# A change to a kernel

A Trainium2 kernel in raw Bass. Each change is traced through the code before it is run; then its result is given, and at the end why.

## The inputs

From the reference program:

~~~python
kernel_name = 'mk_gnn_resnorm_d4_gnn_r32_f0f7fb'
~~~

The reference program's inputs, by name, type and shape:

~~~text
x: float32 [3125, 64]
src: int32 [103125]
dst: int32 [103125]
edge_attr_3: float32 [103125, 3]
edge_attr_32: float32 [103125, 32]
edge_attr_64: float32 [103125, 64]
edge_weight: float32 [103125]
L0_gnn_w_proj: float32 [4, 64, 64]
L0_gnn_radial_score: float32 [4, 64]
L0_gnn_tangential_score: float32 [4, 64]
L0_gnn_radial_distance_scale: float32 []
L0_gnn_w_out: float32 [64, 64]
L1_gnn_w_l: float32 [3, 64, 64]
L1_gnn_b_l: float32 [3, 64]
L1_gnn_w_r: float32 [3, 64, 64]
L1_gnn_gamma: float32 [3, 64]
L1_gnn_beta: float32 [3, 64]
L1_gnn_w_res: float32 [64, 64]
L1_gnn_b_res: float32 [64]
L1_gnn_w_fc: float32 [64, 64]
L1_gnn_b_fc: float32 [64]
L2_gnn_WQ: float32 [64, 64]
L2_gnn_bQ: float32 [64]
L2_gnn_WK: float32 [64, 64]
L2_gnn_bK: float32 [64]
L2_gnn_WV: float32 [64, 64]
L2_gnn_bV: float32 [64]
L2_gnn_WO: float32 [64, 64]
L2_gnn_bO: float32 [64]
L2_gnn_We1: float32 [32, 32]
L2_gnn_be1: float32 [32]
L2_gnn_We2: float32 [32, 8]
L2_gnn_be2: float32 [8]
~~~

## The kernel

This version passes the check below. Parts that the changes do not touch are left out, as marked.

~~~python
import concourse.bass as bass
from concourse import mybir
from contextlib import ExitStack, contextmanager
F32 = mybir.dt.float32
BF16 = mybir.dt.bfloat16
F16 = mybir.dt.float16
I32 = mybir.dt.int32
ALU = mybir.AluOpType
ACT = mybir.ActivationFunctionType
AX = mybir.AxisListType.X
RMAX = bass.bass_isa.ReduceOp.max
P = 128
N, E, F = 3125, 103125, 64
NW = 25
NP = NW * P
FULLW, RESTW = N // P, N % P
H0, H2, DK = 4, 8, 8
# ... lines 18 to 20 left out
TAN = PAIR + 1
ED = 32
U = 5
TILES = -(-E // P)
TAIL0 = TILES * P - E
G = 3
TURN = 2 * G
TT = TILES + TURN
CH = -(-TT // P)
HW = 2 * NW
Q, QN = 4, 16
# ... lines 32 to 34 left out
TURN_BIT, TILE_BIT = 15, 10
# ... lines 36 to 42 left out
BANK = 512
class Phase:
# ... lines 45 to 50 left out
        done = self.ctx.__exit__(*a)
# ... lines 52 to 55 left out
    def sb(self, name, shape, dt=F32):
        return self.ctx.enter_context(self.nc.sbuf_tensor(f"{self.name}_{name}", shape, dt))
    def ps(self, name, shape, dt=F32):
        return self.ctx.enter_context(self.nc.psum_tensor(f"{self.name}_{name}", shape, dt))
    def sem(self, name):
        self.sems.append(self.nc.alloc_semaphore(f"{self.name}_{name}"))
        return self.sems[-1]
class Borrowed(Phase):
    def __init__(self, nc, name, flat, start=0):
        super().__init__(nc, name)
        self.flat, self.at = flat, start
    def sb(self, name, shape, dt=F32):
# ... lines 68 to 82 left out
    def __init__(self, eng, sem, base=0):
        self.eng, self.sem, self.n, self.base = eng, sem, 0, base
# ... lines 85 to 91 left out
_IDENT = {}
def node_linear(nc, ph, tag, src, weights, fin, fout, bias, dst, scale=None):
# ... lines 94 to 103 left out
            def _(pool):
                with pool.Fori(0, NW // U) as i:
                    pool.wait_ge(s_turned_ps, i + 1)
                    pool.tensor_copy(staged[:, :, :], src[:, bass.ds(i * U, U), 0:fin]).then_inc(s_staged, 1)
# ... lines 108 to 123 left out
            def _(act):
                act.sem_inc(s_turned, 1)
                act.sem_inc(s_out_ps, 1)
                with act.Fori(0, NW // U) as i:
                    act.wait_ge(s_turned_ps, i + 2)
                    act.wait_ge(s_out_ps, i + 1)
                    act.copy(turned[0:fin, :, :], turned_ps[0:fin, 0:U, :]).then_inc(s_turned, 1)
# ... lines 131 to 159 left out
def by_node(rows):
    return rows.rearrange("(w p) f -> p w f", p=P)
def build(nc, a, out):
    with Phase(nc, "all") as whole:
        sb, sem = whole.sb, whole.sem
# ... lines 165 to 168 left out
        table_q = dram("table_q", [NP, F])
# ... lines 170 to 181 left out
        flat = counts[:, :, :].rearrange("p b d -> p (b d)")
# ... lines 183 to 187 left out
        most = sb("most", [P, H0 * H2])
        def in_range(v, lo, hi, why):
            return nc.s_assert_within(v, lo, hi, skip_runtime_bounds_check_because=why)
        def least(eng, v, top):
            r = eng.alloc_register()
            eng.reg_alu(r, eng.to_reg(v), top, ALU.min)
            return in_range(eng.snap(r), 0, top, "the smaller of two")
        def is_less(eng, a, b):
            r = eng.alloc_register()
            eng.reg_alu(r, eng.to_reg(a), eng.to_reg(b), ALU.is_lt)
            return in_range(eng.snap(r), 0, 1, "a comparison")
        def at_once(eng, *values):
            for v in values:
                eng.to_reg(v)
# ... lines 202 to 207 left out
        def loop_windows(eng, body, before=None, after=None, again=None):
# ... lines 209 to 227 left out
                def _(sp):
                    if there:
                        sp.dma_start(spilled, flat).then_inc(s, 16)
                    else:
                        sp.dma_start(flat, spilled).then_inc(s, 16)
                    sp.wait_ge(s, 16)
            nc.all_engine_barrier()
        def node_iota(ph):
            iota = ph.sb("iota", [P, P])
# ... lines 237 to 240 left out
                def _(pool):
                    pool.iota(iota[:, :], [[1, P]], base=0, channel_multiplier=0,
                              allow_small_or_imprecise_dtypes=True).then_inc(s, 1)
                    pool.iota(starts[:, :], [[P, NW]], base=0, channel_multiplier=0,
                              allow_small_or_imprecise_dtypes=True).then_inc(s, 1)
                    pool.wait_ge(s, 2)
# ... lines 247 to 253 left out
                def _(sp):
                    sp.dma_start(src_i[:, :], src_kept).then_inc(s, 16)
                    sp.dma_start(dst_f[:, :], dst_kept).then_inc(s, 16)
                    sp.wait_ge(s, 32)
# ... lines 258 to 265 left out
            into = ph.sb(tag + "into", [P, P])
# ... lines 267 to 332 left out
            into = ph.sb(tag + "into", [P, P])
# ... lines 334 to 341 left out
                def match(dve, w, t, s, n):
                    dve.tensor_scalar(rel[:, :], dst_f[:, bass.ds(t, 1)],
                                      starts[:, bass.ds(w, 1)], None, ALU.subtract).then_inc(s, 1)
                    dve.wait_ge(s, n)
                    dve.tensor_scalar(into[:, :], iota[:, :], rel[:, 0:1], None, ALU.is_equal).then_inc(s, 1)
                    dve.wait_ge(s, n + 1)
# ... lines 348 to 385 left out
        with Phase(nc, "first") as first:
            src_i = first.sb("src_i", [P, TT], I32)
            dst_f = first.sb("dst_f", [P, TT])
# ... lines 389 to 572 left out
                        def _(act):
                            act.wait_ge(s_turned, 1)
                            act.copy(src_i[:, :], turn_ps[:, 0, 0:TT]).then_inc(s_copied, 1)
                            act.copy(dst_f[:, :], turn_ps[:, 1, 0:TT]).then_inc(s_copied, 1)
                            act.copy(lens[:, :], turn_ps[:, 2, 0:TT]).then_inc(s_copied, 1)
# ... lines 578 to 585 left out
                spread = ph.sb("spread", [P, A0 + 1])
# ... lines 587 to 589 left out
                s_ld, s_ch, s_less, s_exp, s_rows = (ph.sem(n) for n in ("s_ld", "s_ch", "s_less", "s_exp", "s_rows"))
# ... lines 591 to 624 left out
                    def _(pool):
                        pool.wait_ge(s_top, 1)
                        pool.partition_all_reduce(top_all[:, :, :].rearrange("p a n -> p (a n)"),
                                                  top[:, :, :].rearrange("p a n -> p (a n)"), P, RMAX).then_inc(s_all, 1)
# ... lines 629 to 651 left out
                    def _(act):
                        act.wait_ge(s_less, 2)
                        act.activation(factor_r[:, :, :], logits[:, :, 0:H0], ACT.Exp).then_inc(s_exp, 1)
                        act.activation(factor_t[:, :, :], logits[:, :, H0:A0], ACT.Exp).then_inc(s_exp, 1)
                        act.activation(weight[:, :], lens[:, :], ACT.Exp).then_inc(s_exp, 1)
            with Phase(nc, "edges0") as ph:
# ... lines 658 to 660 left out
                nodes = ph.sb("nodes", [P, P])
# ... lines 662 to 689 left out
                s_seen_dve, s_most_all = ph.sem("s_seen_dve"), ph.sem("s_most_all")
# ... lines 691 to 723 left out
                with nc.Block() as block:
# ... lines 725 to 857 left out
                    def _(act):
# ... lines 859 to 880 left out
                        with act.Fori(0, NW) as w:
                            for side in range(2):
                                hw = act.snap(2 * w + side)
                                cum, end = turn_range(act, bass.ds(hw, 1))
# ... lines 885 to 909 left out
        with Phase(nc, "heads") as first:
            mean = first.sb("mean", [P, NW, F])
            w_out = first.sb("w_out", [F, F])
            with Phase(nc, "heads0") as ph:
# ... lines 914 to 929 left out
                    ph.sem(n) for n in ("s_ld", "s_ch", "s_cast", "s_rest", "s_zero", "s_x"))
# ... lines 931 to 945 left out
                    def _(pool):
                        pool.memset(minus_half[:, :], -0.5)
                        pool.tensor_copy(ident16[:, :], ident[:, :])
                    @block.vector
                    def _(dve):
                        dve.memset(x[:, NW - 1, :], 0.0).then_inc(s_zero, 1)
                        dve.memset(msg[:, :, :], 0.0).then_inc(s_zero, 1)
                        dve.memset(msg_t[:, :], 0.0).then_inc(s_zero, 1)
                        dve.wait_ge(s_ld, 80)
                for k in range(2):
# ... lines 956 to 958 left out
                    s_part, s_cast, s_seen = ph.sem(f"s_part{k}"), ph.sem(f"s_cast{k}"), ph.sem(f"s_seen{k}")
                    s_rads = (s_rad, s_rad2)
                    with nc.Block() as block:
# ... lines 962 to 1042 left out
                        def _(pe):
# ... lines 1044 to 1048 left out
                            def turn(w):
                                pe.wait_ge(s_msg, w + 1)
                                if w:
                                    pe.wait_ge(s_turned_sb, w)
                                nc.tensor.transpose(msg_ps[:, :], msg[:, w % 2, :], ident[:, :]).then_inc(s_turned, 1)
                            for w in range(NW):
                                if w >= U:
                                    pe.wait_ge(s_tan, w - U + 1)
                                for c in range(NW):
                                    if w == 0 and c % U == 0:
                                        pe.wait_ge(s_cast, 3 * (c // U) + 3)
                                    last = nc.tensor.matmul(tan_ps[:, w % U, 0:3 * TAN], counts[:, c, w * P:(w + 1) * P],
# ... lines 1061 to 1072 left out
                    def _(pool):
                        pool.wait_ge(s_deg, 1)
                        pool.partition_all_reduce(deg_top[:, 1:2], deg_top[:, 0:1], P, RMAX).then_inc(s_deg_all, 1)
# ... lines 1076 to 1084 left out
            def exact_first_layer():
                with Borrowed(nc, "exact0", flat) as ph:
                    counts_to_dram(ph, True)
                    tables, iotas = edge_tables(ph), node_iota(ph)
                    src_i, dst_f = tables
# ... lines 1090 to 1098 left out
                    s_ld, s_idx, s_seen, s_rows, s_used, s_ch, s_neg, s_zero = (
                        ph.sem(n) for n in ("s_ld", "s_idx", "s_seen", "s_rows", "s_used", "s_ch", "s_neg", "s_zero"))
                    s_exp, s_ch2, s_ch3 = ph.sem("s_exp"), ph.sem("s_ch2"), ph.sem("s_ch3")
                    with nc.Block() as block:
                        @block.sync
                        def _(sp):
                            sp.wait_ge(s_zero, 1)
                            with nc.allow_non_contiguous_dma("single edges"):
# ... lines 1107 to 1109 left out
                                sp.dma_start(lens[:, TILES - 1:TILES],
                                             a["edge_weight"][E - P:E].rearrange("(p t) -> p t", t=1)).then_inc(s_ld, 16)
# ... lines 1112 to 1116 left out
                        def _(pool):
                            pool.sem_inc(s_used, 1)
                            with pool.Fori(0, TILES) as t:
                                pool.wait_ge(s_used, t + 1)
                                pool.sem_inc(s_seen, 1)
                                pool.tensor_copy(idx[:, :], src_i[:, bass.ds(t, 1)]).then_inc(s_idx, 1)
                                pool.wait_ge(s_idx, t + 1)
                                pool.sem_inc(s_seen, 1)
# ... lines 1125 to 1127 left out
                        def _(dve):
# ... lines 1129 to 1136 left out
                            with dve.Fori(0, TILES) as t:
                                dve.wait_ge(s_rows, 16 * (t + 1))
                                of = score[:, bass.ds(t, 1), :].squeeze(1)
                                dve.tensor_tensor(of, of, row[:, :], ALU.add).then_inc(s_used, 1)
# ... lines 1141 to 1143 left out
                        def _(dve):
                            dve.tensor_scalar(score[:, :, :], score[:, :, :], 0.0, None, ALU.min).then_inc(s_neg, 1)
                        @block.scalar
                        def _(act):
                            act.wait_ge(s_neg, 1)
                            act.activation(score[:, :, :], score[:, :, :], ACT.Exp).then_inc(s_exp, 1)
# ... lines 1150 to 1173 left out
                        def _(dve):
                            dve.tensor_tensor(mean[:, :, :], mean[:, :, :], part_mean[:, :, :], ALU.add).then_inc(s_ch3, 1)
                            dve.wait_ge(s_ch3, 1)
# ... lines 1177 to 1190 left out
                    def _(dve):
                        step = Chain(dve, s_ch2)
                        step(dve.tensor_tensor(tmp[:, :, :], mean[:, :, :], mean[:, :, :], ALU.is_equal))
                        step(dve.memset(y[:, :, :], 0.0))
                        step(dve.copy_predicated(y[:, :, :], tmp[:, :, :].bitcast(I32), mean[:, :, :]))
                        step(dve.tensor_scalar(mean[:, :, :], y[:, :, :], 3.4028234e38, -3.4028234e38, ALU.min, ALU.max))
# ... lines 1197 to 1200 left out
                    def _(pool):
                        norm.on_gpsimd(pool)
                    @block.vector
                    def _(dve):
                        step = Chain(dve, s_ch3)
                        step(dve.scalar_tensor_tensor(y[:, :, :], x[:, :, :], 2.0, y[:, :, :], ALU.mult, ALU.add))
                        norm.on_vector(step, dve, y[:, :, :], x[:, :, :], tmp[:, :, :])
        def dense_sum(tag, parts, dst):
            with Phase(nc, tag) as ph:
                sum_ps = ph.ps("sum_ps", [P, U, BANK])
                s_sum, s_out = ph.sem("s_sum"), ph.sem("s_out")
                with nc.Block() as block:
                    @block.tensor
                    def _(pe):
                        for w in range(NW):
                            if w >= U:
                                pe.wait_ge(s_out, w - U + 1)
                            for c in range(NW):
                                last = nc.tensor.matmul(sum_ps[:, w % U, 0:3 * F], counts[:, c, w * P:(w + 1) * P],
                                                        parts[:, c, :, :].rearrange("p k f -> p (k f)"),
                                                        start=(c == 0), stop=(c == NW - 1))
                            last.then_inc(s_sum, 1)
                    @block.vector
                    def _(dve):
                        for w in range(NW):
                            dve.wait_ge(s_sum, w + 1)
                            dve.tensor_reduce(dst[:, w, 0:F], sum_ps[:, w % U, 0:3 * F].rearrange("p (k f) -> p f k", k=3),
                                              AX, ALU.add).then_inc(s_out, 1)
        def sum_by_edge(tag, h, dst):
            with nc.If(nc.values_load(flags[0:1, 1:2], min_val=0, max_val=1) > 0):
                nc.all_engine_barrier()
                with Borrowed(nc, tag, flat) as ph:
                    tables, iotas = edge_tables(ph), node_iota(ph)
                    s_st = ph.sem("s_st")
                    with nc.Block() as block:
                        @block.sync
                        def _(sp):
                            with nc.allow_non_contiguous_dma("table rows"):
                                sp.dma_start(by_node(table_h), h).then_inc(s_st, 16)
# ... lines 1240 to 1245 stand in the diff
        def split3(step, dve, parts, rest, src):
            step(dve.tensor_copy(parts[:, :, 0, :], src))
# ... lines 1248 to 1251 left out
        with Phase(nc, "rounds") as ph:
# ... lines 1253 to 1260 left out
            s_ld = ph.sem("s_ld")
            with nc.Block() as block:
                @block.scalar
                def _(act):
# ... lines 1265 to 1269 left out
                    for n, name in enumerate(("L1_gnn_b_l", "L1_gnn_gamma", "L1_gnn_beta")):
# ... lines 1271 to 1284 left out
            for r in range(3):
# ... lines 1286 to 1290 left out
                    def _(dve):
                        step = Chain(dve, s_ch)
                        step(dve.tensor_tensor(cat[:, :, 0:F], cat[:, :, 0:F], over(inv_deg[:, :], F), ALU.mult))
# ... lines 1294 to 1296 left out
                with nc.Block() as block:
                    @block.gpsimd
                    def _(pool):
                        norm.on_gpsimd(pool)
# ... lines 1301 to 1314 left out
                with nc.Block() as block:
                    @block.vector
                    def _(dve):
                        step = Chain(dve, s_ch)
                        step(dve.tensor_tensor(h_in, y[:, :, :], residual, ALU.add))
                        if r < 2:
                            split3(step, dve, parts, y[:, :, :], h_in)
# ... lines 1322 to 1324 left out
            with nc.Block() as block:
                @block.gpsimd
                def _(pool):
                    norm.on_gpsimd(pool)
                @block.vector
                def _(dve):
                    step = Chain(dve, s_ch)
# ... lines 1332 to 1338 stand in the diff
            lift = layer.sb("lift", [P, H2])
            with Phase(nc, "kvq") as ph:
                kv = ph.sb("kv", [P, NW, 2 * F])
# ... lines 1342 to 1349 left out
                with nc.Block() as block:
                    @block.sync
                    def _(sp):
                        sp.dma_start(b2[:, :], a["L2_gnn_be2"].partition_broadcast(P)).then_inc(s_w, 16)
                        for n, name in enumerate("QKVO"):
                            sp.dma_start(w_sq[:, n, :], a["L2_gnn_W" + name]).then_inc(s_w, 16)
                            sp.dma_start(b_sq[:, n, :], a["L2_gnn_b" + name].partition_broadcast(P)).then_inc(s_w, 16)
                        sp.wait_ge(s_w, 144)
                node_linear(nc, None, "q", x, w_sq[:, 0, :], F, F, b_sq[:, 0, :], q)
                node_linear(nc, None, "kv", x, w_sq[:, 1:3, :].rearrange("p a f -> p (a f)"), F, 2 * F,
                            b_sq[:, 1:3, :].rearrange("p a f -> p (a f)"), kv)
                s_st, s_ch, s_top, s_all, s_half = (ph.sem(n) for n in ("s_st", "s_ch", "s_top", "s_all", "s_half"))
                s_bound, s_root = ph.sem("s_bound"), ph.sem("s_root")
                with nc.Block() as block:
                    @block.sync
                    def _(sp):
                        with nc.allow_non_contiguous_dma("table rows"):
                            sp.dma_start(by_node(table_kv), kv[:, :, :]).then_inc(s_st, 16)
                        sp.wait_ge(s_st, 16)
# ... lines 1369 to 1374 left out
                        pool.wait_ge(s_bound, 1)
                        pool.tensor_tensor(bound[:, :], bound[:, :], half[:, :], ALU.pow).then_inc(s_root, 1)
# ... lines 1377 to 1384 stand in the diff
                        dve.tensor_reduce(top[:, 2 * H2:3 * H2], most[:, :].rearrange("p (j h) -> p h j", h=H2), AX,
                                          ALU.max).then_inc(s_top, 1)
# ... lines 1387 to 1392 left out
            def attend(tag, clamped):
                with Phase(nc, tag) as ph:
                    src_i = ph.sb("src_i", [P, TT], I32)
# ... lines 1396 to 1401 stand in the diff
                    into = ph.sb("into", [P, 2, G, P])
                    ahead = ph.sb("ahead", [P, 2, G, P], BF16)
                    into_t = ph.sb("into_t", [P, 2, G, P])
                    prod = ph.sb("prod", [P, 2, G, H2 * (DK + 1)])
                    score = ph.sb("score", [P, 2, G * H2])
                    values = ph.sb("values", [P, 2, G, 2 * F + H2])
                    sums = ph.sb("sums", [P, F])
# ... lines 1409 to 1416 stand in the diff
                    s_seen_dve = ph.sem("s_seen_dve")
                    s_rows = [ph.sem(f"s_rows{g}") for g in range(4)]
                    s_eas = [ph.sem(f"s_ea{h}") for h in range(2)]
                    s_biases = [ph.sem(f"s_bias{g}") for g in range(4)]
                    SC = 2 if clamped else 1
                    def of_window(eng, w):
                        hw, why = eng.snap(2 * w), "pairs of turns"
                        cum, _ = turn_range(eng, bass.ds(hw, 1))
                        _, end = turn_range(eng, bass.ds(hw + 1, 1))
                        return (in_range(eng.snap(cum >> 1), 0, NW * TILES, why), in_range(eng.snap(end >> 1), 1, NW * TILES, why), hw)
# ... lines 1427 to 1433 stand in the diff
                                for g in range(4):
                                    pool.wait_ge(s_idx, 4 * i + g + 1)
                                    pool.wait_ge(s_m, 4 * i + g + 1)
                                    pool.sem_inc(s_seen, 1)
# ... lines 1438 to 1442 left out
                        def _(sp):
                            sp.dma_start(src_i[:, :], src_kept).then_inc(s_ld, 16)
                            sp.dma_start(dst_f[:, :], dst_kept).then_inc(s_ld, 16)
                            with sp.Fori(0, NW) as w:
                                cum, end, hw = of_window(sp, w)
                                rlo = sp.snap(load_word(sp, 2, bass.ds(hw, 1)) >> TILE_BIT)
                                with sp.Fori(cum, end) as v:
                                    for g in range(4):
# ... lines 1451 to 1456 stand in the diff
                                        with nc.allow_non_contiguous_dma("rows"):
                                            sp.dma_start(bias[:, g], bias_kept[bass.ds(first_row, G * P), :].rearrange("(t p) h -> p t h", p=P)
# ... lines 1459 to 1466 stand in the diff
                        def _(dve):
# ... lines 1468 to 1496 stand in the diff
                                dve.tensor_tensor(nine[:, :, :, DK], bias[:, g], lift[:, :].unsqueeze(1).broadcast_to([P, G, H2]),
                                                  ALU.add).then_inc(s_prod, 1)
# ... lines 1499 to 1503 left out
                            def weigh(v, g):
                                h, mine = g % 2, rows[:, g * G:(g + 1) * G, F:2 * F]
                                dve.wait_ge(s_exp, 4 * v + g + 1)
                                dve.tensor_tensor(values[:, h, :, 0:F].rearrange("p j (h d) -> p j h d", d=DK),
                                                  mine.rearrange("p j (h d) -> p j h d", d=DK),
                                                  values[:, h, :, F:F + H2].unsqueeze(3).broadcast_to([P, G, H2, DK]),
                                                  ALU.mult).then_inc(s_m, 1)
                            start_lo = in_range(dve.snap(load_word(dve, 2, slice(0, 1)) >> TILE_BIT), 0, TILES, "first tile")
# ... lines 1512 to 1539 stand in the diff
                            act.sem_inc(s_free, 1)
                            act.sem_inc(s_sum_st, 16)
# ... lines 1542 to 1560 stand in the diff
                                act.copy(sums[:, :], acc[:, F + H2:2 * F + H2]).then_inc(s_free, 1)
                                act.wait_ge(s_free, w + 2)
                                act.dma_start(edge_sum[bass.ds(w, 1)].squeeze(0), sums[:, :]).then_inc(s_sum_st, 16)
                            act.wait_ge(s_sum_st, 16 * NW + 16)
                        @block.tensor
# ... lines 1566 to 1594 stand in the diff
                                            last = nc.tensor.matmul(acc[:, 0:2 * F + H2], into[:, h, j, :], values[:, h, j, :],
                                                                    start=False, stop=True, skip_group_check=True)
                                        last.then_inc(s_half, 1)
            def exact_shift():
                with Borrowed(nc, "exact2", flat) as ph:
                    counts_to_dram(ph, True)
                    tables, iotas = edge_tables(ph), node_iota(ph)
                    src_i, dst_f = tables
# ... lines 1603 to 1609 left out
                    s_st, s_dst, s_idx, s_seen, s_k, s_q, s_used, s_steps, s_ld = (
                        ph.sem(n) for n in ("s_st", "s_dst", "s_idx", "s_seen", "s_k", "s_q", "s_used", "s_steps", "s_ld"))
                    with nc.Block() as block:
# ... lines 1613 to 1619 stand in the diff
                                                 ).then_inc(s_ld, 16)
                            sp.wait_ge(s_st, 16)
                            sp.wait_ge(s_ld, 64)
                        @block.gpsimd
                        def _(pool):
                            pool.sem_inc(s_used, 1)
                            pool.wait_ge(s_dst, 1)
                            pool.wait_ge(s_st, 16)
                            with pool.Fori(0, TILES) as t:
                                pool.wait_ge(s_used, t + 1)
                                pool.sem_inc(s_seen, 1)
                                pool.tensor_copy(idx[:, 0:1], src_i[:, bass.ds(t, 1)])
                                pool.tensor_copy(idx[:, 1:2], dst_in[:, bass.ds(t, 1)]).then_inc(s_idx, 1)
                                pool.wait_ge(s_idx, t + 1)
                                pool.sem_inc(s_seen, 1)
                                pool.indirect_dma_start(k_row[:, :], None, table_kv,
                                                        bass.IndirectOffsetOnAxis(ap=idx[:, 0:1], axis=0)).then_inc(s_k, 16)
                                pool.indirect_dma_start(q_row[:, :], None, table_q,
                                                        bass.IndirectOffsetOnAxis(ap=idx[:, 1:2], axis=0)).then_inc(s_q, 16)
                        @block.vector
                        def _(dve):
                            dve.tensor_scalar(dst_in[:, :], dst_f[:, :], 0.0, None, ALU.max).then_inc(s_dst, 1)
                            dve.wait_ge(s_ld, 64)
                            with dve.Fori(0, TILES) as t:
                                n = 2 * t
                                dve.wait_ge(s_k, 16 * (t + 1))
                                dve.wait_ge(s_q, 16 * (t + 1))
                                of = score[:, bass.ds(t, 1), :].squeeze(1)
                                dve.tensor_tensor(prod[:, :], k_row[:, 0:F], q_row[:, :], ALU.mult).then_inc(s_steps, 1)
                                dve.wait_ge(s_steps, n + 1)
                                dve.tensor_reduce(of, prod[:, :].rearrange("p (h d) -> p h d", d=DK), AX, ALU.add).then_inc(s_steps, 1)
                                dve.wait_ge(s_steps, n + 2)
                                dve.tensor_tensor(of, of, bias[:, bass.ds(t, 1), :].squeeze(1), ALU.add).then_inc(s_used, 1)
                    subtract_largest(ph, "largest2", score, bias, dst_f, iotas)
                    s_new, s_zero = ph.sem("s_new"), ph.sem("s_zero")
                    with nc.Block() as block:
                        @block.vector
                        def _(dve):
                            dve.memset(lift[:, :], 0.0).then_inc(s_zero, 1)
                        @block.sync
                        def _(sp):
                            with nc.allow_non_contiguous_dma("rows"):
                                for t0 in range(0, TT, TT // 4):
                                    sp.dma_start(bias_kept[BATCH + t0 * P:BATCH + (t0 + TT // 4) * P, :].rearrange("(t p) h -> p t h", p=P),
                                                 bias[:, t0:t0 + TT // 4, :]).then_inc(s_new, 16)
                            sp.wait_ge(s_new, 64)
# ... lines 1666 to 1674 left out
                    def _(pool):
                        pool.wait_ge(s_low, 1)
                        pool.partition_all_reduce(low[:, 1:2], low[:, 0:1], P, RMAX).then_inc(s_all, 1)
# ... lines 1678 to 1711 left out
                    def _(pool):
                        norm.on_gpsimd(pool)
                    @block.vector
                    def _(dve):
                        step = Chain(dve, s_ch2)
                        step(dve.tensor_tensor(y[:, :, :], y[:, :, :], x[:, :, :], ALU.add))
                        norm.on_vector(step, dve, y[:, :, :], x[:, :, :], tmp[:, :, :])
        with Phase(nc, "last") as ph:
# ... lines 1720 to 1726 left out
                def _(sp):
                    with nc.allow_non_contiguous_dma("rows"):
                        sp.dma_start(sums[:, :, :], edge_sum.rearrange("w p f -> p w f")).then_inc(s_ct, 16)
                    sp.wait_ge(s_ct, 16)
                @block.vector
                def _(dve):
                    step = Chain(dve, s_ch)
                    split3(step, dve, parts, y[:, :, :], x[:, :, :])
# ... lines 1735 to 1738 left out
            with nc.Block() as block:
                @block.gpsimd
                def _(pool):
                    norm.on_gpsimd(pool)
# ... lines 1743 to 1752 left out
                def _(sp):
                    sp.wait_ge(s_res, 1)
                    with nc.allow_non_contiguous_dma("rows"):
                        sp.dma_start(by_node(out[0:FULLW * P]), x[:, 0:FULLW, :]).then_inc(s_out, 16)
                        sp.dma_start(out[FULLW * P:N], x[0:RESTW, FULLW, :]).then_inc(s_out, 16)
                    sp.wait_ge(s_out, 32)
# ... lines 1759 to 1776 left out
~~~

## The check

Each version is built for the chip and then run in the instruction-level simulator with its race detector on. The run must end, and the outputs must be finite and agree with the reference within bounds. A version can fail by a data race, a semaphore race, a deadlock, NaN or inf, wrong values, a read of memory that it has not written, or a refusal by the build. The simulator fills memory that was never written with NaN and refuses most reads of bytes that still belong to an earlier tile.

## Change 1, to the kernel above

~~~diff
--- before.py
+++ after.py
@@ -1240,6 +1240,12 @@
                             sp.wait_ge(s_st, 16)
                     nc.all_engine_barrier()
                     edge_sums(ph, tag + "_sums", table_h, None, dst, tables, iotas)
+                    s_wiped = ph.sem("s_wiped")
+                    with nc.Block() as block:
+                        @block.vector
+                        def _(dve):
+                            dve.memset(flat[:, 0:ph.at], 0.0).then_inc(s_wiped, 1)
+                            dve.wait_ge(s_wiped, 1)
                 nc.all_engine_barrier()
             nc.end_ifs()
             nc.all_engine_barrier()
@@ -1332,7 +1338,7 @@
                     step(dve.tensor_tensor(y[:, :, :], y[:, :, :], x[:, :, :], ALU.add))
                     norm.on_vector(step, dve, y[:, :, :], x[:, :, :], cat[:, :, 0:F])
         with Phase(nc, "attention") as layer:
-            q = layer.sb("q", [P, NW, F])
+            q = layer.sb("q", [P, NW + 1, F])
             attn = layer.sb("attn", [P, NW, F + H2])
             w_sq = layer.sb("w_sq", [F, 4, F])
             b_sq = layer.sb("b_sq", [P, 4, F])
@@ -1377,8 +1383,9 @@
                     @block.vector
                     def _(dve):
                         step = Chain(dve, s_ch)
-                        step(dve.tensor_scalar(q[:, :, :], q[:, :, :], float(DK) ** -0.5, None, ALU.mult))
-                        for n, of in enumerate((q[:, :, :], kv[:, :, 0:F])):
+                        step(dve.memset(q[:, NW, :], 0.0))
+                        step(dve.tensor_scalar(q[:, 0:NW, :], q[:, 0:NW, :], float(DK) ** -0.5, None, ALU.mult))
+                        for n, of in enumerate((q[:, 0:NW, :], kv[:, :, 0:F])):
                             step(dve.tensor_tensor(sq[:, :, :], of, of, ALU.mult))
                             step(dve.tensor_reduce(norms[:, :, :], sq[:, :, :].rearrange("p w (h d) -> p w h d", d=DK), AX, ALU.add))
                             step(dve.tensor_reduce(top[:, n * H2:(n + 1) * H2], norms[:, :, :].rearrange("p w h -> p h w"), AX, ALU.max))
@@ -1396,6 +1403,7 @@
                     dst_f = ph.sb("dst_f", [P, TT])
                     zeros = ph.sb("zeros", [P, 2 * F + H2])
                     nodes = ph.sb("nodes", [P, P])
+                    starts = ph.sb("starts", [P, NW + 1])
                     idx = ph.sb("idx", [P, 4 * G], I32)
                     rows = ph.sb("rows", [P, 4 * G, 2 * F])
                     bias = ph.sb("bias", [P, 4, G, H2])
@@ -1409,8 +1417,8 @@
                     t_ps = ph.ps("t_ps", [P, 2, 2 * BANK], BF16)
                     q_ps = ph.ps("q_ps", [P, 2, BANK])
                     acc = ph.ps("acc", [P, BANK])
-                    s_ld, s_init, s_nodes, s_idx, s_seen, s_ea = (
-                        ph.sem(n) for n in ("s_ld", "s_init", "s_nodes", "s_idx", "s_seen", "s_ea_go"))
+                    s_ld, s_init, s_idx, s_seen, s_ea = (
+                        ph.sem(n) for n in ("s_ld", "s_init", "s_idx", "s_seen", "s_ea_go"))
                     s_into, s_ahead, s_t, s_tc, s_q, s_prod, s_score, s_exp, s_m, s_half, s_free, s_sum_st = (
                         ph.sem(n) for n in ("s_into", "s_ahead", "s_turned_ps", "s_turned", "s_query", "s_prod", "s_score",
                                             "s_exp", "s_weighted", "s_half_done", "s_acc_free", "s_sums_stored"))
@@ -1427,7 +1435,9 @@
                     with nc.Block() as block:
                         @block.gpsimd
                         def _(pool):
-                            pool.iota(nodes[:, :], [[1, P]], base=-P, channel_multiplier=0,
+                            pool.iota(nodes[:, :], [[1, P]], base=0, channel_multiplier=0,
+                                      allow_small_or_imprecise_dtypes=True).then_inc(s_init, 1)
+                            pool.iota(starts[:, :], [[P, NW + 1]], base=0, channel_multiplier=0,
                                       allow_small_or_imprecise_dtypes=True).then_inc(s_init, 1)
                             pairs = in_range(load_word(pool, 0, slice(HW, HW + 1)), 1, NW * TILES, "half of all turns")
                             with pool.Fori(0, pairs) as i:
@@ -1451,6 +1461,8 @@
                                         if g % 2 == 0:
                                             base = least(sp, sp.snap(rlo + 2 * TURN * (v - cum) + g * G), TILES)
                                         h, tile = g % 2, base + (g % 2) * G
+                                        firsts = [least(sp, sp.snap((tile + j) * P), E - P) for j in range(G)]
+                                        at_once(sp, *firsts)
                                         sp.wait_ge(s_prod, 4 * v + g + 1)
                                         sp.sem_inc(s_ea, 1)
                                         first_row = in_range(sp.snap(tile * P + BATCH), 0, BATCH + (TT - G) * P, "rows of three tiles")
@@ -1459,8 +1471,7 @@
                                                          ).then_inc(s_biases[g], 16)
                                         sp.wait_ge(s_half, 4 * v + g + 1)
                                         sp.sem_inc(s_ea, 1)
-                                        for j in range(G):
-                                            e0 = least(sp, sp.snap((tile + j) * P), E - P)
+                                        for j, e0 in enumerate(firsts):
                                             sp.dma_start(values[:, h, j, F + H2:2 * F + H2],
                                                          a["edge_attr_64"][bass.ds(e0, P), :]).then_inc(s_eas[h], 16)
                         @block.vector
@@ -1468,29 +1479,30 @@
                             dve.memset(zeros[:, :], 0.0).then_inc(s_init, 1)
                             dve.sem_inc(s_m, 4)
                             dve.sem_inc(s_prod, 4)
-                            dve.sem_inc(s_into, 1)
                             dve.wait_ge(s_ld, 32)
-                            dve.wait_ge(s_init, 2)
+                            dve.wait_ge(s_init, 3)
                             def next_idx(base, g):
                                 dve.tensor_copy(idx[:, g * G:(g + 1) * G], src_i[:, bass.ds(base + (g % 2) * G, G)]).then_inc(s_idx, 1)
-                            def match(base, v, g):
+                            def match_ahead(w, base, v, g):
                                 h, k = g % 2, 4 * v + g
                                 dve.wait_ge(s_t, k + 1)
                                 for j in range(G):
-                                    last = dve.tensor_scalar(ahead[:, h, j, :], nodes[:, :], dst_f[:, bass.ds(base + h * G + j, 1)],
-                                                             None, ALU.is_equal)
+                                    last = dve.tensor_scalar(ahead[:, h, j, :], nodes[:, :], starts[:, bass.ds(w, 1)],
+                                                             dst_f[:, bass.ds(base + h * G + j, 1)], ALU.add, ALU.is_equal)
                                 last.then_inc(s_ahead, 1)
+                            def match_into(w, base, v, g):
+                                h, k = g % 2, 4 * v + g
                                 dve.wait_ge(s_half, k + 1)
                                 for j in range(G):
-                                    last = dve.tensor_scalar(into[:, h, j, :], nodes[:, :], dst_f[:, bass.ds(base + h * G + j, 1)],
-                                                             None, ALU.is_equal)
+                                    last = dve.tensor_scalar(into[:, h, j, :], nodes[:, :], starts[:, bass.ds(w, 1)],
+                                                             dst_f[:, bass.ds(base + h * G + j, 1)], ALU.add, ALU.is_equal)
                                 last.then_inc(s_into, 1)
                             def scores(base_next, v, g):
                                 h, k, mine = g % 2, 4 * v + g, rows[:, g * G:(g + 1) * G, 0:F]
                                 nine = prod[:, h].rearrange("p j (h d) -> p j h d", d=DK + 1)
                                 dve.wait_ge(s_rows[g], 16 * G * (v + 1))
                                 next_idx(base_next, g)
-                                dve.wait_ge(s_q, k + 1)
+                                dve.wait_ge(s_q, k + 3)
                                 dve.tensor_tensor(nine[:, :, :, 0:DK], mine.rearrange("p j (h d) -> p j h d", d=DK),
                                                   q_ps[:, h, 0:G * F].rearrange("p (j h d) -> p j h d", d=DK, h=H2), ALU.mult)
                                 dve.wait_ge(s_biases[g], 16 * (v + 1))
@@ -1512,28 +1524,31 @@
                             start_on = least(dve, dve.snap(start_lo + TURN), TILES)
                             for g in range(4):
                                 next_idx(start_on if g > 1 else start_lo, g)
+                            for g in range(2):
+                                match_ahead(0, start_lo, 0, g)
+                            match_into(0, start_lo, 0, 0)
                             with dve.Fori(0, NW) as w:
                                 cum, end, hw = of_window(dve, w)
                                 rlo = dve.snap(load_word(dve, 2, bass.ds(hw, 1)) >> TILE_BIT)
                                 rlo_next = dve.snap(load_word(dve, 2, bass.ds(hw + 2, 1)) >> TILE_BIT)
-                                dve.wait_ge(s_into, 4 * cum + 1)
-                                dve.sem_inc(s_seen_dve, 1)
-                                dve.tensor_scalar(nodes[:, :], nodes[:, :], float(P), None, ALU.add).then_inc(s_nodes, 1)
-                                dve.wait_ge(s_nodes, w + 1)
-                                dve.sem_inc(s_seen_dve, 1)
                                 with dve.Fori(cum, end) as v:
                                     done = dve.snap(rlo + 2 * TURN * (v - cum))
                                     bases = [least(dve, done, TILES), least(dve, dve.snap(done + TURN), TILES)]
-                                    left = in_range(dve.snap(end - v - 2 + (1 << TURN_BIT)), 0, 1 << (TURN_BIT + 1), "turns left")
-                                    ended = in_range(dve.snap(1 - ((left >> TURN_BIT) & 1)), 0, 1, "one bit")
-                                    on = dve.snap(done + 2 * TURN)
-                                    on = dve.snap(on + ended * (rlo_next - on))
+                                    going = is_less(dve, v + 1, end)
+                                    w_next = in_range(dve.snap(w + 1 - going), 0, NW, "one past the last at most")
+                                    on = in_range(dve.snap(rlo_next + going * (done + 2 * TURN - rlo_next)), 0, 1 << 16, "tiles")
                                     nexts = [least(dve, on, TILES), least(dve, dve.snap(on + TURN), TILES)]
-                                    match(bases[0], v, 0)
+                                    at_once(dve, *bases, w_next, *nexts)
                                     for g in range(4):
+                                        if g < 2:
+                                            match_ahead(w, bases[1], v, g + 2)
+                                        else:
+                                            match_ahead(w_next, nexts[0], v + 1, g - 2)
                                         scores(nexts[g // 2], v, g)
                                         if g < 3:
-                                            match(bases[(g + 1) // 2], v, g + 1)
+                                            match_into(w, bases[(g + 1) // 2], v, g + 1)
+                                        else:
+                                            match_into(w_next, nexts[0], v + 1, 0)
                                         weigh(v, g)
                         @block.scalar
                         def _(act):
@@ -1542,19 +1557,20 @@
                             act.preload_act_table(ACT.Exp)
                             def copy_turned(v, g):
                                 act.wait_ge(s_t, 4 * v + g + 3)
+                                act.wait_ge(s_q, 4 * v + g + 1)
                                 act.copy(into_t[:, g % 2], t_ps[:, g % 2, 0:G * P].rearrange("p (j n) -> p j n", n=P)).then_inc(s_tc, 1)
+                            copy_turned(0, 0)
+                            copy_turned(0, 1)
                             with act.Fori(0, NW) as w:
                                 cum, end, hw = of_window(act, w)
                                 with act.Fori(cum, end) as v:
-                                    copy_turned(v, 0)
                                     for g in range(4):
                                         k = 4 * v + g
+                                        copy_turned(v + (g + 2) // 4, (g + 2) % 4)
                                         act.wait_ge(s_score, SC * k + SC)
                                         act.wait_ge(s_half, k + 1)
                                         act.activation(values[:, g % 2, :, F:F + H2], score[:, g % 2].rearrange("p (j h) -> p j h", h=H2),
                                                        ACT.Exp).then_inc(s_exp, 1)
-                                        if g < 3:
-                                            copy_turned(v, g + 1)
                                 act.wait_ge(s_half, 4 * end + 2)
                                 act.copy(attn[:, bass.ds(w, 1), :].squeeze(1), acc[:, 0:F + H2])
                                 act.wait_ge(s_sum_st, 16 * w + 16)
@@ -1566,29 +1582,37 @@
                         def _(pe):
                             pe.sem_inc(s_half, 2)
                             pe.sem_inc(s_t, 2)
-                            pe.wait_ge(s_init, 2)
-                            def spread(w, v, g):
+                            pe.sem_inc(s_q, 2)
+                            pe.wait_ge(s_init, 3)
+                            def turn(v, g):
                                 h, k = g % 2, 4 * v + g
                                 pe.wait_ge(s_ahead, k + 1)
                                 for j in range(G):
                                     last = nc.tensor.transpose(t_ps[:, h, j * P:(j + 1) * P], ahead[:, h, j, :], ident16[:, :])
                                 last.then_inc(s_t, 1)
+                            def query(w, v, g):
+                                h, k = g % 2, 4 * v + g
                                 pe.wait_ge(s_tc, k + 1)
                                 for j in range(G):
                                     last = nc.tensor.matmul(q_ps[:, h, j * F:(j + 1) * F], into_t[:, h, j, :],
                                                             q[:, bass.ds(w, 1), :].squeeze(1), start=True, stop=True)
                                 last.then_inc(s_q, 1)
+                            turn(0, 0)
+                            turn(0, 1)
+                            query(0, 0, 0)
                             with pe.Fori(0, NW) as w:
                                 cum, end, hw = of_window(pe, w)
                                 pe.wait_ge(s_free, w + 1)
                                 nc.tensor.matmul(acc[:, 0:2 * F + H2], zeros[:, 0:P], zeros[:, :], start=True, stop=True)
                                 with pe.Fori(cum, end) as v:
-                                    spread(w, v, 0)
+                                    w_next = in_range(pe.snap(w + 1 - is_less(pe, v + 1, end)), 0, NW, "one past the last at most")
+                                    at_once(pe, w_next)
                                     for g in range(4):
-                                        if g < 3:
-                                            spread(w, v, g + 1)
+                                        pe.wait_ge(s_tc, 4 * v + g + 1)
+                                        turn(v + (g + 2) // 4, (g + 2) % 4)
+                                        query(w if g < 3 else w_next, v + (g + 1) // 4, (g + 1) % 4)
                                         h, k = g % 2, 4 * v + g
-                                        pe.wait_ge(s_into, k + 2)
+                                        pe.wait_ge(s_into, k + 1)
                                         pe.wait_ge(s_eas[h], 16 * G * (2 * v + g // 2 + 1))
                                         pe.wait_ge(s_m, k + 5)
                                         for j in range(G):
@@ -1613,7 +1637,7 @@
                         @block.sync
                         def _(sp):
                             with nc.allow_non_contiguous_dma("table rows"):
-                                sp.dma_start(by_node(table_q), q[:, :, :]).then_inc(s_st, 16)
+                                sp.dma_start(by_node(table_q), q[:, 0:NW, :]).then_inc(s_st, 16)
                                 for t0 in range(0, TT, TT // 4):
                                     sp.dma_start(bias[:, t0:t0 + TT // 4, :],
                                                  bias_kept[BATCH + t0 * P:BATCH + (t0 + TT // 4) * P, :].rearrange("(t p) h -> p t h", p=P)
~~~

### Trace

1. The hunks in order.
- `sum_by_edge`: new `s_wiped`, and a Vector memset of `flat[:, 0:ph.at]`.
- `q` grows to `[P, NW + 1, F]`, 256 B more per partition.
- kvq: memset of `q[:, NW, :]`; later operations take `q[:, 0:NW, :]`.
- `attend` buffers: new `starts [P, 26]`, 104 B; `s_nodes` goes.
- Pool: `nodes` iota base is 0 instead of -P; a second iota fills `starts`.
- SP: `firsts` is computed before the waits.
- Vector: `match` is split into `match_ahead` and `match_into`; the `nodes` update and `sem_inc(s_into, 1)` go; `w_next` is new and `on` is rewritten; the `s_q` wait becomes k + 3.
- ACT: `copy_turned` runs two batches ahead and waits on `s_q`.
- PE: `spread` is split into `turn` (two ahead) and `query` (one ahead); `s_q` is seeded with 2; the `s_into` wait becomes k + 1.
- `exact_shift` stores `q[:, 0:NW, :]`.

2. The wipe. It runs in its own Block after `edge_sums`, with `s_wiped` at 1 and a wait for 1. Could it overlap the last work of `edge_sums`? The body of `edge_sums` is left out. Elsewhere the kernel follows one Block directly by another that depends on it: the load of `w_sq` on SP is followed by `node_linear`, with only SP waiting for 144. A Block therefore ends with engines joined, and the explicit barrier after the wipe orders later readers. Zero is a legal memset value for `flat`. No fault is visible.

3. `q` column 25. `step(dve.memset(q[:, NW, :], 0.0))` writes it before the phase ends, and the other 25 columns come from `node_linear`. Its output lines are left out, but the printed source slice is by `bass.ds(i * U, U)` over NW // U = 5 trips, which covers 25 windows. `by_node(table_q)` has 25 windows and the DMA takes `q[:, 0:NW, :]`, so shapes agree. The norms use 0:NW too. Closed.

4. Initial values. `s_init` gets one increment from the Vector memset and two from the Pool iotas. Vector and PE wait for 3, which is the whole total, so no subset can satisfy the wait. `nodes` is 0..127 and `starts[w]` is 128w; the old first window also had -128 + 128 = 0. The sum stays below 3328, exact in fp32. Both scalars of `tensor_scalar` are `[P, 1]` F32 columns; the Trainium skill (Vector engine page) requires two pointer scalars to share a dtype, which holds. The order of arguments, two scalars then two ops, agrees with the `ALU.min, ALU.max` call. Nothing writes `nodes` afterwards, so the removed `s_into` and `s_nodes` waits guarded a write that no longer exists.

5. `ahead` and `t_ps`, with k = 4v + g.
- `match_ahead(k)` waits `s_t >= k + 1`. Seed 2 plus one per turn means turn m leaves m + 3; turn k-2, the previous reader of the same half, leaves k + 1. For k = 0, 1 the seed suffices.
- `turn(k)` waits `s_ahead >= k + 1`, reached by match k.
- In iteration k, turn k+2 overwrites bank k % 2 of `t_ps`, last read by ACT copy k. `pe.wait_ge(s_tc, 4 * v + g + 1)` is k + 1, the value copy k leaves. The PE write and the ACT read of one bank are thus separated, as the PSUM page of the Trainium skill demands by bank and quadrant.

6. `into_t`. Copy k waits `s_t >= k + 3`, turn k itself, and `s_q >= k + 1`. Query m leaves m + 3, so query k-2 leaves k + 1: the previous reader of that half. The seed of 2 admits copies 0 and 1.

7. `q_ps`. Query k+1 in iteration k writes the half that `scores(k-1)` read. Is there a wait? PE iteration k-1 waited `s_m >= (k - 1) + 5` before its accumulation. Vector seeds 4 and weigh m leaves m + 5, so weigh k-1 is complete; it waited for exp k-1, which follows the scores of k-1. At k = 1, query 2 follows `s_m >= 5`, weigh 0. Query 1 has no earlier reader. While scores k reads half k % 2, the PE writes the other half, a different bank since each half is 512 fp32. `dve.wait_ge(s_q, k + 3)` is query k exactly. Closed.

8. `into`, `values` and the accumulator. `match_into(k)` waits `s_half >= k + 1`; accumulation m leaves m + 3, so k-2 has released that half. Without the seed, match k leaves `s_into` at k + 1, the new PE wait. `values` is freed by the same `s_half` count on ACT, SP and Vector. `acc` is opened after `s_free >= w + 1`; queries for the next window touch `q_ps` only, never `acc`.

9. Deadlock, iteration k.
- Vector first needs turn k (PE iteration k-2), then query k (PE iteration k-1), then accumulation k-1, then exp k.
- PE iteration k needs copy k (ACT iteration k-2), ahead k+2 (first in Vector iteration k), copy k+1 (ACT iteration k-1), into k (Vector iteration k-1), then weigh k.
- ACT iteration k needs turn k+2 and query k, then the score.

Sequence for k = 0: ahead 2, turn 2, copy 2 after query 0 gives `s_q` = 3, scores 0, exp 0, weigh 0, accumulation 0. Query 1 needs copy 1, which ACT issued before its loop. For k = 7 the same sequence is entered after accumulation 6. `match_into(k + 1)` stands before weigh k but needs only accumulation k-1, so no cycle forms.

10. Window boundary. In the last trip of window w, the PE runs turns for K and K+1 before its last accumulation, and ACT makes both copies inside its own loop before waiting `4 * end + 2`. The last accumulation 4·end - 1 leaves that value. ACT then frees `acc`, and PE waits `s_free >= w + 2` for window w+1. No PE work that ACT still needs lies behind that wait.

11. Values at the boundary. `going = is_less(dve, v + 1, end)`: mid-window it is 1, so `w_next` = w and `on` = done + 12. In the last trip it is 0, so `w_next` = w + 1 and `on` = `rlo_next`. PE computes the same `w_next`. The next trip's `bases[0]` is the same number, and `next_idx` uses the same `nexts`. Batches 2 and 3 use `bases[1]` with w, as `match_ahead(w, bases[1], v, g + 2)` and `bases[(g + 1) // 2]` agree: g + 1 = 1 gives 0, 2 and 3 give 1.

12. Very last trip: w = 24, `w_next` = 25. `starts` and `q` have 26 columns, so index 25 is inside. `dst_f` column at most TILES + 5, below TT = TILES + 6. Extra copy K+1 needs `s_q >= K + 2`, left by query K-1; query K needs copy K. All surplus work ends, and its results are not read. Word `hw + 2` = 50 was read before the change as well, and Pool reads word HW = 50 of its row.

13. SP. `firsts` holds the same three starts, moved before the waits; DMA sizes and semaphore counts are unchanged. Register demand of `at_once` on SP, Vector and PE cannot be totalled: the register count and its reuse are not in the printed lines. The old loops also formed twelve `least` values on SP, so growth there is small.

14. Weighing. Each shifted wait matches its seed, and every two-deep buffer has its last reader waited for. The riskiest access is query k+1 into `q_ps` one batch early, closed by `pe.wait_ge(s_m, k + 5)` of the preceding iteration. The remaining doubt is register pressure and the unseen body of `edge_sums`. The forecast is a pass.

Verdict before the run: it passes the check (chance of passing: 80 in 100).

### Result

The version passed the check.

## Why change 1 passed

A near version deadlocked:

~~~text
DeadlockException: Deadlock detected!
simulate(): machine quiescent with 19 timeline(s) still parked — deadlock:
  Core 0: PE waits for ACT, ACT waits for PE.
  The program has branches, so an instruction said to be still to come may never run.
  Core 0: PE is stuck at I-11754 (Matmult, kernel.py:1590): edges2_s_turned (Sem108) is 0 and must be >= 1. ACT I-11603 (TensorCopy, kernel.py:1555) would add 1, but ACT is stuck at it; 5 more instructions would add to it.
[cut]
~~~

From that version to this one:

~~~diff
--- before.py
+++ after.py
@@ -1241,4 +1241,10 @@
                     nc.all_engine_barrier()
                     edge_sums(ph, tag + "_sums", table_h, None, dst, tables, iotas)
+                    s_wiped = ph.sem("s_wiped")
+                    with nc.Block() as block:
+                        @block.vector
+                        def _(dve):
+                            dve.memset(flat[:, 0:ph.at], 0.0).then_inc(s_wiped, 1)
+                            dve.wait_ge(s_wiped, 1)
                 nc.all_engine_barrier()
             nc.end_ifs()
@@ -1497,5 +1503,5 @@
                                 dve.wait_ge(s_rows[g], 16 * G * (v + 1))
                                 next_idx(base_next, g)
-                                dve.wait_ge(s_q, k + 1)
+                                dve.wait_ge(s_q, k + 3)
                                 dve.tensor_tensor(nine[:, :, :, 0:DK], mine.rearrange("p j (h d) -> p j h d", d=DK),
                                                   q_ps[:, h, 0:G * F].rearrange("p (j h d) -> p j h d", d=DK, h=H2), ALU.mult)
@@ -1577,4 +1583,5 @@
                             pe.sem_inc(s_half, 2)
                             pe.sem_inc(s_t, 2)
+                            pe.sem_inc(s_q, 2)
                             pe.wait_ge(s_init, 3)
                             def turn(v, g):
~~~

The delicate place is the start of the new pipeline. `copy_turned` now also waits `act.wait_ge(s_q, 4 * v + g + 1)`, so that the query matmuls that last read that half of `into_t` have finished. ACT therefore needs `s_q >= 1` for copy 0, while query 0, the first instruction to add to `s_q`, waits `pe.wait_ge(s_tc, k + 1)`, which copy 0 supplies. Without a seed, each waits for the other.

The line that breaks the circle is `pe.sem_inc(s_q, 2)`. It lets copies 0 and 1 through, one for each half of `into_t`. Afterwards query m leaves m + 3, so copy k is released by query k-2, its half's last reader. `scores` must then wait `k + 3`, the value query k leaves. With the seed and a wait of `k + 1`, query k-2 would already satisfy it (not run).

The near version lacks the seed and waits `k + 1`. Its message names this circle: PE is stuck at a Matmult (I-11754) with `edges2_s_turned` at 0, needing 1, and ACT at the TensorCopy (I-11603) that would add it. `s_tc` is the semaphore named `s_turned`. The rule comes from the code's counts, and the message confirms it. The memset in `sum_by_edge` also differs, but nothing in the message concerns it.

On a chip. No chip run of this version is shown, and a pass in the simulator leaves that open.

The trace in hindsight. The forecast was right. Step 6 decided it: "The seed of 2 admits copies 0 and 1", with copy k released by query k-2. Step 9 then followed the counts through k = 0 and found no cycle. Step 14 called the early query into `q_ps` the riskiest access; the near version shows that the start of ACT and PE was the place that broke. Step 2 rested on the left-out body of `edge_sums` and on an inference about how Blocks end. Step 13 left register demand open; the pass shows that this build accepted it. Step 3 rested partly on the left-out output lines of `node_linear`. The pass leaves none of these as a fault in this run.

To carry over. When a software-pipelined loop gains a buffer-free wait between two engines, check that the first pass through each buffer half is admitted, by a seed or by leaving the wait out on that pass, and that with a seed every other wait on that semaphore is shifted by the seed's amount.
